# A change to a kernel

A Trainium2 kernel in raw Bass. Each change is traced through the code before it is run; then its result is given, and at the end why.

## The inputs

From the reference program:

~~~python
kernel_name = 'mk_seq_preln_d4_jaxref_r8_1ccb7e'
~~~

The reference program's inputs, by name, type and shape:

~~~text
L0_attn_x: float32 [8, 256, 128]
L0_attn_q_w: float32 [128, 128]
L0_attn_q_b: float32 [128]
L0_attn_k_w: float32 [128, 128]
L0_attn_k_b: float32 [128]
L0_attn_v_w: float32 [128, 128]
L0_attn_v_b: float32 [128]
L0_attn_o_w: float32 [128, 128]
L0_attn_o_b: float32 [128]
L0_ffn_w_gate: float32 [352, 128]
L0_ffn_w_up: float32 [352, 128]
L0_ffn_w_down: float32 [128, 352]
L1_attn_W_in: float32 [4, 512, 128]
L1_attn_conv_w: float32 [4, 256, 4]
L1_attn_conv_b: float32 [4, 256]
L1_attn_W_x: float32 [4, 40, 256]
L1_attn_W_dt: float32 [4, 256, 8]
L1_attn_b_dt: float32 [4, 256]
L1_attn_A_log: float32 [4, 256, 16]
L1_attn_Dp: float32 [4, 256]
L1_attn_W_out: float32 [4, 128, 256]
L1_attn_ln_w: float32 [4, 128]
L1_attn_ln_b: float32 [4, 128]
L1_ffn_w1_w: float32 [512, 128]
L1_ffn_w1_s: float32 [512]
L1_ffn_w2_w: float32 [512, 128]
L1_ffn_w2_s: float32 [512]
L1_ffn_h1_w: float32 [512, 512]
L1_ffn_h1_s: float32 [512]
L1_ffn_h2_w: float32 [512, 512]
L1_ffn_h2_s: float32 [512]
L1_ffn_w3_w: float32 [128, 512]
L1_ffn_w3_s: float32 [128]
L2_attn_w_attn: float32 [384, 128]
L2_attn_w_proj: float32 [128, 128]
L2_ffn_gate_w: float32 [8, 128]
L2_ffn_gate_b: float32 [8]
L2_ffn_w1: float32 [8, 512, 128]
L2_ffn_b1: float32 [8, 512]
L2_ffn_w2: float32 [8, 128, 512]
L2_ffn_b2: float32 [8, 128]
L3_attn_A_param: float32 [128]
L3_attn_B_vec: float32 [128]
L3_attn_C_vec: float32 [128]
L3_attn_D_vec: float32 [128]
L3_attn_W_proj: float32 [128, 128]
L3_attn_b_proj: float32 [128]
L3_attn_gamma: float32 [128]
L3_attn_beta: float32 [128]
L3_ffn_W_up: float32 [512, 128]
L3_ffn_W_down: float32 [128, 512]
L3_ffn_W_q: float32 [512, 128]
L3_ffn_keys: float32 [4, 64, 2, 64]
L3_ffn_down_embed: float32 [512, 128]
L3_ffn_up_embed: float32 [512, 128]
~~~

## The kernel

This version passes the check below. Parts that the changes do not touch are left out, as marked.

~~~python
from contextlib import ExitStack
import numpy as np
import concourse.bass as bass
from concourse import mybir
F32 = mybir.dt.float32
BF16 = mybir.dt.bfloat16
I32 = mybir.dt.int32
U32 = mybir.dt.uint32
ALU = mybir.AluOpType
ACT = mybir.ActivationFunctionType
AX = mybir.AxisListType
NT = 16
CH = 256
# ... lines 14 to 18 left out
        self.eng, self.fn, self.deps, self.cost, self.table = eng, fn, deps, cost, table
        self.tok, self.end, self.dma, self.rank, self.before = None, 0.0, None, 0.0, None
# ... lines 21 to 27 left out
class Eng:
    def __init__(self, name, sem, base, each):
        self.name, self.sem, self.n, self.ops, self.seen = name, sem, 0, [], {}
        self.base, self.each, self.t, self.table = base, each, 0.0, None
# ... lines 32 to 40 left out
    def emit(self, op):
# ... lines 42 to 45 left out
        for d in op.deps:
            sem, v = d.tok
            if self.seen.get(sem.name, 0) < v:
                self.seen[sem.name] = v
                self.ops.append(lambda e, sem=sem, v=v: e.wait_ge(sem.sem, v))
        self.t = op.end = start + op.cost
        fn = op.fn
        if op.dma:
# ... lines 54 to 56 left out
            self.ops.append(lambda e: fn(e).then_inc(sem.sem, 16))
        else:
            self.n += 1
            op.tok = (self, self.n)
            self.ops.append(lambda e: fn(e).then_inc(self.sem, 1))
# ... lines 62 to 70 left out
class Line:
    now, all = None, []
    def __init__(self):
        self.q, self.at = {}, {}
    def put(self, op):
        q = self.q.setdefault(op.eng.name, [])
        op.before = q[-1] if q else None
        q.append(op)
        Line.all.append(op)
def merge(lines):
# ... lines 81 to 85 left out
    while left:
# ... lines 87 to 101 left out
        _, ln, name, op = best
# ... lines 103 to 107 left out
        self.t, self.free = t, []
class Place:
    def __init__(self, mem, size, banks, vz=None, ring_sems=None):
        self.mem, self.size, self.banks, self.at, self.k = mem, size, banks, 0, 0
# ... lines 112 to 114 left out
    def get(self, *shape, dt=F32):
        n = 1
        for s in shape:
            n *= s
        words = n if dt != BF16 else (n + 1) // 2
        assert self.at + words <= self.size, (self.at, words, self.size)
        a = self.mem[:, self.at:self.at + words]
        self.at += words + (words & 1)
        if dt != F32:
            a = a.bitcast(dt)
        return shaped(a, shape)
    def bank(self):
        b = self.banks[self.k % len(self.banks)]
        self.k += 1
        return b
# ... lines 130 to 141 left out
        for _ in range(4):
# ... lines 143 to 163 left out
CONST, NCONST = cols([("ident", 128), ("hm", 16), ("ones4", 4, 32), ("ones1", 4, 32), ("tri", 128),
# ... lines 165 to 170 left out
L1F, NL1F = cols([("s1", 4), ("s2", 4), ("h1s", 4), ("h2s", 4), ("w3s", 128)])
L2A, NL2A = cols([("q", 128), ("k", 128), ("v", 128), ("proj", 128)])
MO, NMO = cols([("gw", 8), ("gb", 8), ("b1", 8, 4), ("b2", 128)])
L3A, NL3A = cols([("a", 1), ("b", 1), ("c", 1), ("d", 1), ("proj", 128), ("pb", 128), ("gamma", 128), ("beta", 128)])
L3F, NL3F = cols([("up", 512), ("down", 4, 128), ("q", 512), ("keys", 4, 128), ("de", 512), ("ue", 4, 128)])
def program(nc, ap, upto=99):
    with ExitStack() as ctx:
        def sb(name, shape, dt=F32):
            return ctx.enter_context(nc.sbuf_tensor(name, shape, dt))
        def sem(name):
            return ctx.enter_context(nc.semaphore(name))
        PE = Eng("pe", sem("s_pe"), 0.02, 4.2 / 2400)
        D = Eng("dve", sem("s_dve"), 0.09, 1 / 960)
# ... lines 184 to 191 stand in the diff
        setup = Line()
        Line.all = []
        Line.now = setup
        X = sb("X", [128, NT, 128])
        xin = ap["x"].rearrange("(i p) f -> p i f", p=128)
        packs = {}
        def load_pack(name, spec, n):
            t = sb("w_" + name, [128, n])
            packs[name] = (t, spec, SP.load(t[:, :], ap[name], DmaSem("d_" + name, sem("d_" + name)), nbytes=512 * n))
        load_pack("const", CONST, NCONST)
        x_sem = [DmaSem(f"d_x{i}", sem(f"d_x{i}")) for i in range(4)]
        def load_x(i):
            return SP.load(X[:, 4 * i:4 * i + 4, :], xin[:, 4 * i:4 * i + 4, :], x_sem[i], nbytes=1 << 18)
# ... lines 205 to 211 left out
        for name, spec, n in (("mb", MB, 4 * NMB), ("l1f", L1F, NL1F),
                              ("l2a", L2A, NL2A), ("mo", MO, NMO), ("l3a", L3A, NL3A), ("l3f", L3F, NL3F)):
            load_pack(name, spec, n)
        def w(pack, name, base=0):
            t, spec, _ = packs[pack]
            at, n, shape = spec[name]
            return shaped(t[:, base + at:base + at + n], shape)
        def wt(pack):
            return packs[pack][2]
        ident, hm, tri, bd = (w("const", n) for n in ("ident", "hm", "tri", "bd"))
# ... lines 222 to 227 left out
        wdT = sb("wdT", [128, 3, 128])
        Aneg = sb("Aneg", [128, 4, 32])
        Apow = sb("Apow", [128, 256])
        Wrev = sb("Wrev", [128, 256])
        asg = sb("asg", [128, 12])
        banks = [Bank(ctx.enter_context(nc.psum_tensor(f"ps{i}", [128, 512], F32))) for i in range(8)]
        def ring_sems(name):
            return [DmaSem(f"d_{name}{i}", sem(f"d_{name}{i}")) for i in range(RING)]
        def place(name, size, bk):
# ... lines 237 to 244 stand in the diff
            done[c] = last[T] = [t]
        t_mh = P(lambda e: e.memset(mhalf[:, :], -0.5), n=2)
        t_on = P(lambda e: e.memset(onesF[:, :], 1.0), n=256)
        t_xsp = {}
        for M in Ms:
# ... lines 250 to 256 stand in the diff
            n = nb * 16
            x3 = x.rearrange("p (b k) -> p b k", k=16)
            am, sc, inv = (T.get(nb) for _ in range(3))
            t = D(lambda e: e.tensor_reduce(am, x3, AX.X, ALU.max, apply_absolute_value=True), dep, n=n)
            t1 = D(lambda e: e.tensor_scalar(sc, am, 1.0 / 6.0, 1e-12, ALU.mult, ALU.max), t, n=nb)
            t = D(lambda e: e.reciprocal(inv, sc), t1, n=nb)
            t = D(lambda e: e.tensor_scalar(inv, inv, 1.0 - 2.0 ** -22, None, ALU.mult), t, n=nb)
            t = D(lambda e: e.tensor_tensor(x3, x3, bc(inv.unsqueeze(2), nb, 16), ALU.mult), t, n=n)
            t2 = D(lambda e: e.tensor_single_scalar(tmp.bitcast(I32), x.bitcast(I32), 0x7F800000, ALU.bitwise_and), t, n=n // 2)
            t2 = D(lambda e: e.tensor_scalar(tmp, tmp, 1.0, 1.5 * 2.0 ** 22, ALU.max, ALU.mult), t2, n=n // 2)
            t = D(lambda e: e.tensor_tensor(x, x, tmp, ALU.add), t2, n=n)
            t = D(lambda e: e.tensor_tensor(x, x, tmp, ALU.subtract), t, n=n)
            return D(lambda e: e.tensor_tensor(x3, x3, bc(sc.unsqueeze(2), nb, 16), ALU.mult), t, n=n)
        def setup_ffn0(T):
            T.reset()
            tq = quant(T, wq4, 70, T.get(1120), t_l0f)
            out = []
            for dst, at in ((wgT, 0), (wuT, 384)):
                b = T.bank()
                for i in range(3):
                    n = 128 if i < 2 else 96
                    t = PE(lambda e, b=b, i=i, n=n, at=at: e.transpose(
                        b.t[:, i * 128:i * 128 + n], wq4[0:n, at + i * 128:at + i * 128 + 128], ident[0:n, 0:n]),
                        tq, b.free, wt("const"), n=80)
                t = A(lambda e, b=b, dst=dst: e.copy(dst[:, :], b.t[:, 0:352]), t, n=352)
                b.free = [t]
                out.append(t)
            b = T.bank()
            for i in range(3):
                n = 128 if i < 2 else 96
                t = PE(lambda e, b=b, i=i, n=n: e.transpose(
                    b.t[0:n, i * 128:i * 128 + 128], wq4[:, 768 + i * 128:768 + i * 128 + n], ident), b.free, n=80)
            t1 = A(lambda e, b=b: e.copy(wdT[:, 0:2, :], b.t[:, 0:256].rearrange("p (a b) -> p a b", a=2)), t, n=256)
            t2 = A(lambda e, b=b: e.copy(wdT[0:96, 2, :], b.t[0:96, 256:384]), n=128)
            b.free = [t1, t2]
            return out + [t2]
# ... lines 293 to 298 left out
        def setup_l3a():
# ... lines 300 to 303 left out
            ta = D(lambda e: e.memset(Apow[:, 0:1], 1.0), n=1)
            tw = D(lambda e: e.tensor_tensor(Wrev[:, 255:256], bp, cp, ALU.mult), wt("l3a"), n=1)
            for k in range(8):
                n = 1 << k
                ta = D(lambda e, n=n, k=k: e.tensor_scalar(Apow[:, n:2 * n], Apow[:, 0:n], asg[:, k:k + 1], None, ALU.mult),
                       ta, t, n=n)
# ... lines 310 to 321 left out
        def turn(T, xn, dst, toks, scale=1.0, bias=0.0):
# ... lines 323 to 337 left out
        def X2(c):
            return X[:, 2 * c:2 * c + 2, :]
        def ps2(b):
            return b.t[:, 0:CH].rearrange("p (a b) -> p a b", a=2)
        def row(a):
            return bc(a.unsqueeze(1), 2, 128)
        def add_x(c, b, t, *more):
            t = D(lambda e: e.tensor_tensor(X2(c), ps2(b), X2(c), ALU.add), t, *more, n=CH)
            b.free = [t]
            return t
        def spread_v(T, v, tv, dep):
            v4 = v.rearrange("p i (g j e) -> p i g j e", g=4, j=4)
            return [P(lambda e, j=j: e.tensor_copy(
# ... lines 351 to 353 left out
        def count_spikes(cur, acc, out, t, n):
            t = D(lambda e: e.tensor_scalar(acc, cur, STEPS[0], None, ALU.is_gt), t, n=n // 2)
            for k in range(1, 4):
                to = acc if k < 3 else out
                t = D(lambda e, k=k, to=to: e.scalar_tensor_tensor(to, cur, STEPS[k], acc, ALU.is_gt, ALU.add), t, n=n)
            return t
        def l0_attn(T, c, done):
            T.reset()
            xn, xT = T.get(2, 128), T.get(CH)
# ... lines 363 to 369 stand in the diff
            b = T.bank()
            for i, name in enumerate(("q", "k")):
                t = PE(lambda e, i=i, name=name: e.matmul(b.t[:, i * CH:i * CH + CH], w("l0a", name), xT, start=True, stop=True),
                       tx, b.free, wt("l0a"), n=CH)
            t = [A(lambda e, i=i, name=name: e.activation(cur[:, i, :], b.t[:, i * CH:i * CH + CH], ACT.Identity,
                                                          bias=w("l0a", name + "b")), t, n=CH) for i, name in enumerate(("q", "k"))]
            b.free = t
            tq = count_spikes(cur, acc, qk, t, 512)
            qT, kT = qk[:, 0, :], qk[:, 1, :]
            bv = T.bank()
            for i in range(2):
                t = PE(lambda e, i=i: e.matmul(bv.t[:, i * 128:i * 128 + 128], xT[:, i * 128:i * 128 + 128], w("l0a", "v"),
                                               start=True, stop=True), tx, bv.free, n=128)
            vt, va = xn, T.get(2, 128)
            t = D(lambda e: e.tensor_tensor(vt, ps2(bv), row(w("l0a", "vb")), ALU.add), t, tx, n=CH)
# ... lines 385 to 387 left out
            NK = 6
            km = [T.get(CH, dt=BF16) for _ in range(NK)]
            kfree = [None] * NK
            yT, r = cur[:, 0, :], cur[:, 1, :]
            pfree = [None] * NP
            SC = 1.0 / (16.0 * float(np.sqrt(8.0)))
            nb = T.bank()
            others = [x for x in T.banks if x is not nb]
            count = [0]
            def scores(j):
                out = []
                for g in range(4):
                    h, n = 4 * g + j, count[0]
                    count[0] += 1
                    bk, kk, s = others[n % len(others)], n % NK, n % NP
                    tm = D(lambda e, h=h, kk=kk: e.tensor_scalar(km[kk], kT, hm[:, h:h + 1], None, ALU.mult), tq, kfree[kk], n=CH // 4)
                    for kt in range(2):
                        t = PE(lambda e, bk=bk, kt=kt, kk=kk: e.matmul(
                            bk.t[:, kt * CH:kt * CH + CH], km[kk][:, kt * 128:kt * 128 + 128], qT, start=True, stop=True),
                            tm, bk.free, n=CH // 4)
                    kfree[kk] = t
                    t = A(lambda e, s=s, bk=bk: e.activation(Pr[s], bk.t[:, :], ACT.Exp, scale=SC), t, pfree[s], table="exp")
                    bk.free = [t]
                    out.append((s, t))
                return out
            def pv(j, ps):
                for kt in range(2):
                    for what in range(2):
                        for g in range(4):
                            s, t = ps[g]
                            lhs = T.vz[:, kt, j, 32 * g:32 * g + 32] if what == 0 else ones4[:, j, :]
                            last = PE(lambda e, s=s, lhs=lhs, g=g, what=what, kt=kt: e.matmul(
                                nb.t[32 * g:32 * g + 32, what * CH:what * CH + CH], lhs, Pr[s][:, kt * CH:kt * CH + CH],
                                start=(j == 0 and kt == 0 and what == 0), stop=(j == 3 and kt == 1),
                                skip_group_check=True), t, tvz, nb.free, n=CH // 4)
# ... lines 423 to 425 left out
            prev = scores(0)
            for j in range(4):
                if NP >= 8:
                    nxt = scores(j + 1) if j < 3 else None
                    t = pv(j, prev)
                else:
                    t = pv(j, prev)
                    nxt = scores(j + 1) if j < 3 else None
                prev = nxt
# ... lines 435 to 440 left out
        def l0_ffn(T, c, done, tw):
            T.reset()
            xn, tmp, xT, h, htmp = T.get(2, 128), T.get(CH), T.get(CH), T.get(2, 352), T.get(704)
# ... lines 444 to 448 left out
            for i in range(2):
                bg, bu = T.bank(), T.bank()
                lhs = xT[:, i * 128:i * 128 + 128]
                t1 = PE(lambda e, bg=bg, lhs=lhs: e.matmul(bg.t[:, 0:352], lhs, wgT[:, :], start=True, stop=True), tx, tw, bg.free, n=352)
                t2 = PE(lambda e, bu=bu, lhs=lhs: e.matmul(bu.t[:, 0:352], lhs, wuT[:, :], start=True, stop=True), bu.free, n=352)
                gi = g[i]
                t1 = A(lambda e, gi=gi, bg=bg: e.activation(gi, bg.t[:, 0:352], ACT.Silu), t1, n=352, table="silu")
                bg.free = [t1]
                t2 = D(lambda e, i=i, gi=gi, bu=bu: e.tensor_tensor(h[:, i, :], bu.t[:, 0:352], gi, ALU.mult), t1, t2, n=352)
# ... lines 458 to 477 left out
        R = [TS.get(2, 2, CH) for _ in range(4)]
# ... lines 479 to 482 left out
        def mamba(T, c, done, ready):
# ... lines 484 to 494 left out
            def front(l, t_h):
# ... lines 496 to 547 left out
                tdt = D(lambda e: e.scalar_tensor_tensor(dt, v, 0.0, ex, ALU.max, ALU.add), t)
                tdu = D(lambda e: e.tensor_tensor(dtu, dt, u, ALU.mult), tdt, tu)
# ... lines 550 to 552 left out
                ts = D(lambda e: e.tensor_tensor(R1[64:128, :], XD[64:128, :], S[64:128, :], ALU.subtract), ts, twdt, n=CH)
                ts = D(lambda e: e.tensor_copy(S[64:128, :], R1[64:128, :]), ts, n=CH // 2)
                ts = D(lambda e: e.tensor_tensor(S[96:128, :], R1[96:128, :], S[96:128, :], ALU.subtract), ts, n=CH)
                return tdt, tdu, tu, tz, ts
            def scan(l, tdt, tdu, ts):
# ... lines 558 to 577 left out
                for g in range(8):
# ... lines 579 to 582 left out
                    for k in range(4):
                        at = 4 * g + k
                        t1 = A(lambda e, k=k, r=r, q=q, half=half, l=l, at=at: e.activation(dA[r][:, k, :], R[q][:, half, 0, :], ACT.Exp,
                                                                                 scale=Aneg[:, l, at:at + 1]),
                               tr[q], fA[r], ready, n=336, table="exp")
                    E = P if g in BY_POOL else D
                    t2 = E(lambda e, s=s, q=q, half=half: e.tensor_tensor(G[s], bc(R[q][:, half, 1, :].unsqueeze(1), 4, CH), Br, ALU.mult),
# ... lines 590 to 592 left out
                    t3 = D(lambda e, s=s, r=r: e.tensor_tensor_scan(line(G[s]), line(dA[r]), line(G[s]), 0.0, ALU.mult, ALU.add),
                           t1, t2, n=1024)
                    fA[r] = t3
                    E = D if g in BY_DVE else P
                    t4 = E(lambda e, s=s: e.tensor_tensor(G[s], G[s], Cr, ALU.mult), t3, trep, n=1024)
# ... lines 598 to 609 left out
            def tail(l, t, tu, tz):
# ... lines 611 to 613 left out
                for half in range(2):
                    ty.append(D(lambda e, half=half: e.scalar_tensor_tensor(
                        y[:, half, :], u[:, half, :], m("dp")[:, half:half + 1], yb.t[:, half * CH:half * CH + CH],
                        ALU.mult, ALU.add), t, n=CH))
                yb.free = ty
                t = YZ(lambda e: e.tensor_tensor(y, y, z, ALU.mult), ty, tz)
                b = bank()
                for i in range(2):
                    for k in range(2):
                        t1 = PE(lambda e, b=b, i=i, k=k: e.matmul(b.t[:, i * 128:i * 128 + 128], y[:, k, i * 128:i * 128 + 128],
                                                                  m("wout")[:, k, :], start=k == 0, stop=k == 1), t, b.free, n=128)
                t = D(lambda e, b=b: e.tensor_tensor(Hs, ps2(b), Hs, ALU.add), t1, n=CH)
                b.free = [t]
                return t
            for l in range(4):
                tdt, tdu, tu, tz, ts = front(l, t_h)
                yield
                t = scan(l, tdt, tdu, ts)
                yield
                t_h = tail(l, t, tu, tz)
            t = D(lambda e: e.tensor_tensor(X2(c), X2(c), Hs, ALU.add), t_h, n=CH)
            done_with(T, c, t)
        def l1_ffn(T, c, done):
# ... lines 637 to 644 stand in the diff
                if n < NCH:
                    k = n % NR1
                    tw.append(SP.load(ring[k], ap["l1x"][n], T.ring_sems[k], rfree[k], done, nbytes=512 * 512))
            def used(n, t):
                rfree[n % NR1] = t
                load()
            for _ in range(NR1):
                load()
            tn = norm(T, X2(c), xn, done)
            tx = turn(T, xn, xT, tn)
            tl = []
            gf = [None, None]
            for k in range(4):
                b = T.bank()
                cs = slice(k * 128, k * 128 + 128)
                t1 = PE(lambda e, b=b, cs=cs: e.matmul(b.t[:, 0:CH], ring[0][:, cs], xT, start=True, stop=True),
                        tx, b.free, tw[0], wt("l1f"), n=CH)
                t2 = PE(lambda e, b=b, cs=cs: e.matmul(b.t[:, CH:2 * CH], ring[1][:, cs], xT, start=True, stop=True), tw[1], n=CH)
                if k == 3:
                    used(0, t1)
                    used(1, t2)
                t1 = A(lambda e, b=b, k=k: e.activation(g[k % 2], b.t[:, 0:CH], ACT.Silu, scale=w("l1f", "s1")[:, k:k + 1]),
                       t2, gf[k % 2], n=CH, table="silu")
                t2 = D(lambda e, b=b, k=k: e.scalar_tensor_tensor(ha[:, k, :], b.t[:, CH:2 * CH], w("l1f", "s2")[:, k:k + 1], g[k % 2],
                                                                ALU.mult, ALU.mult), t1, n=CH)
                b.free = [t1, t2]
                gf[k % 2] = t2
                tl.append(t2)
            for src, dst, wn, at in ((ha, hb, "h1", 2), (hb, ha, "h2", 6)):
                nl = []
                for m in range(4):
                    b = T.bank()
                    wm = ring[(at + m) % NR1]
                    for k in range(4):
                        t = PE(lambda e, b=b, k=k, wm=wm, src=src: e.matmul(
                            b.t[:, 0:CH], wm[:, k * 128:k * 128 + 128], src[:, k, :], start=k == 0, stop=k == 3),
                            tl[k], b.free, tw[at + m], n=CH)
                    used(at + m, t)
                    t = A(lambda e, b=b, m=m, wn=wn, dst=dst: e.activation(dst[:, m, :], b.t[:, 0:CH], ACT.Gelu,
                                                                         scale=w("l1f", wn + "s")[:, m:m + 1]), t, n=CH, table="gelu")
                    b.free = [t]
                    nl.append(t)
                tl = nl
            w3 = ring[10 % NR1]
            b, t = by_tiles(T, [ha[:, k, :] for k in range(4)], [w3[:, k * 128:k * 128 + 128] for k in range(4)], [tl, tw[10]])
            t = D(lambda e: e.tensor_tensor(xn, ps2(b), row(w("l1f", "w3s")), ALU.mult), t, n=CH)
            b.free = [t]
            return D(lambda e: e.tensor_tensor(X2(c), X2(c), xn, ALU.add), t, n=CH)
        def l2_attn(T, c, done):
            T.reset()
            xn, xT, qT, kT = T.get(2, 128), T.get(CH), T.get(CH), T.get(CH)
# ... lines 696 to 699 left out
            tx = turn(T, xn, xT, tn)
            def phi(b, n, out, t, free):
                src = b.t[:, 0:n]
                t1 = D(lambda e: e.tensor_scalar(mn[:, 0:n], src, 0.0, None, ALU.min), t, free, n=n)
                t2 = A(lambda e: e.activation(ex[:, 0:n], mn[:, 0:n], ACT.Exp), t1, n=n, table="exp")
                t3 = D(lambda e: e.scalar_tensor_tensor(out, src, 0.0, ex[:, 0:n], ALU.max, ALU.add), t2, n=n)
                b.free = [t3]
                return t3
            b = T.bank()
            t = PE(lambda e, b=b: e.matmul(b.t[:, 0:CH], w("l2a", "q"), xT, start=True, stop=True), tx, b.free, wt("l2a"), n=CH)
            tq = phi(b, CH, qT, t, None)
            b = T.bank()
            t = PE(lambda e, b=b: e.matmul(b.t[:, 0:CH], w("l2a", "k"), xT, start=True, stop=True), b.free, n=CH)
            tk = phi(b, CH, kT, t, tq)
            b = T.bank()
            t = PE(lambda e, b=b: e.matmul(b.t[:, 0:128], xT[:, 0:128], w("l2a", "k"), start=True, stop=True), b.free, n=128)
            tkt = phi(b, 128, kt, t, tk)
            b = T.bank()
            for i in range(2):
                t = PE(lambda e, b=b, i=i: e.matmul(b.t[:, i * 128:i * 128 + 128], xT[:, i * 128:i * 128 + 128], w("l2a", "v"),
                                                    start=True, stop=True), b.free, n=128)
            tv = A(lambda e, b=b: e.copy(vv, ps2(b)), t, n=CH)
            b.free = [tv]
            tvz = spread_v(T, vv, tv, [done, T.vz_free])
            b = T.bank()
            PE(lambda e, b=b: e.matmul(b.t[:, 0:128], kt, vv[:, 0, :], start=True, stop=True), tkt, tv, b.free, n=128)
            t = PE(lambda e, b=b: e.matmul(b.t[:, 128:256], kt, onesF[:, 0:128], start=True, stop=True), t_on, n=128)
            t1 = D(lambda e, b=b: e.tensor_tensor(Sb, b.t[:, 0:128], bd, ALU.mult), t, n=128)
            tS = D(lambda e, b=b: e.tensor_tensor(Zb, b.t[:, 128:256], bd, ALU.mult), n=128)
            b.free = [tS]
            nd = T.bank()
            num, den = nd.t[:, 0:CH], nd.t[:, CH:2 * CH]
            others = [x for x in T.banks if x is not nd]
# ... lines 733 to 739 stand in the diff
            pf = [None] * NP
            count = [0]
            def scores(j):
                out = []
                for pair in range(2):
                    n = count[0]
                    count[0] += 1
                    b, s = others[n % len(others)], n % NP
                    for i in range(2):
                        h, r = 4 * (2 * pair + i) + j, (2 * n + i) % NK
                        tm = A(lambda e, r=r, h=h: e.activation(kmr[r], kT, ACT.Identity, scale=hm[:, h:h + 1]), tk, kf[r], n=CH)
                        for ti in range(2):
                            ts = slice(ti * 128, ti * 128 + 128)
                            t = PE(lambda e, b=b, r=r, i=i, ts=ts, ti=ti: e.matmul(
                                b.t[:, i * CH + ti * 128:i * CH + ti * 128 + 128], kmr[r][:, ts], qT[:, ts], start=True, stop=True),
                                tm, tq, b.free, n=128)
                        kf[r] = t
                    p4 = Pr[s].rearrange("p a b c -> p (a b) c")
                    t = D(lambda e, b=b, p4=p4: e.tensor_tensor(p4, b.t[:, :].rearrange("p (a b) -> p a b", a=4),
                                                                bc(tri.unsqueeze(1), 4, 128), ALU.mult), t, pf[s])
                    b.free = [t]
                    out += [(s, i, t) for i in range(2)]
                return out
            def pv(j, ps):
                for ti in range(2):
                    for g in range(4):
                        s, i, t = ps[g]
                        PE(lambda e, s=s, i=i, g=g, ti=ti: e.matmul(
                            num[32 * g:32 * g + 32, ti * 128:ti * 128 + 128], T.vz[:, ti, j, 32 * g:32 * g + 32],
                            Pr[s][:, i, ti, :], start=False, stop=j == 3, skip_group_check=True), t, tvz, n=32)
                for g in range(4):
                    s, i, t = ps[g]
                    last = PE(lambda e, s=s, i=i, g=g: e.matmul(den[32 * g:32 * g + 32, :], ones1[:, j, :],
                                                                Pr[s][:, i, :, :].rearrange("p a b -> p (a b)"),
                                                                start=False, stop=j == 3, skip_group_check=True), n=64)
                    pf[s] = last
                return last
            prev = scores(0)
            for j in range(4):
                nxt = scores(j + 1) if j < 3 else None
                t = pv(j, prev)
                prev = nxt
            T.vz_free = t
            t = D(lambda e: e.tensor_scalar(mn, den, 1e-6, None, ALU.add), t, n=CH)
            t = D(lambda e: e.reciprocal(ex, mn), t, n=1500)
            t = D(lambda e: e.tensor_tensor(xT, num, ex, ALU.mult), t, n=CH)
            nd.free = [t]
            b, t = by_tiles(T, [xT], [w("l2a", "proj")], t)
            return add_x(c, b, t)
        def l2_ffn(T, c, done):
            T.reset()
            xn, xT = T.get(2, 128), T.get(CH)
            lg, m8, ix = T.get(2, 8), T.get(2, 8), T.get(2, 8, dt=U32)
            ixf, mk = T.get(2, 1), T.get(2, 8)
            mT = T.get(CH)
            hd = [T.get(4, CH) for _ in range(2)]
            hfree = [None, None]
            def load(n):
                k = n % RING
                return SP.load(ring[k], ap["mox"][n // 2][:, n % 2 * 512:n % 2 * 512 + 512], T.ring_sems[k], rfree[k], done,
                               nbytes=512 * 512)
            ring, rfree = [T.get(512) for _ in range(RING)], [None] * RING
            tl = [load(n) for n in range(RING)]
            tn = norm(T, X2(c), xn, done)
            tx = turn(T, xn, xT, tn)
            b = T.bank()
            for i in range(2):
                t = PE(lambda e, b=b, i=i: e.matmul(b.t[:, i * 8:i * 8 + 8], xT[:, i * 128:i * 128 + 128], w("mo", "gw"),
                                                    start=True, stop=True), tx, b.free, wt("mo"), n=64)
            t = D(lambda e, b=b: e.tensor_tensor(lg, b.t[:, 0:16].rearrange("p (a b) -> p a b", a=2),
                                                 bc(w("mo", "gb").unsqueeze(1), 2, 8), ALU.add), t, n=16)
# ... lines 811 to 821 left out
            ta = add_x(c, b, t, tn)
            for x in range(8):
                hx, w1, w2 = hd[x % 2], ring[2 * x % RING], ring[(2 * x + 1) % RING]
                th = []
                for k in range(4):
# ... lines 827 to 830 left out
                    t = A(lambda e, b=b, x=x, k=k, hx=hx: e.activation(hx[:, k, :], b.t[:, 0:CH], ACT.Relu,
                                                                     bias=w("mo", "b1")[:, x, k:k + 1]), t, hfree[x % 2], n=CH)
# ... lines 833 to 842 left out
                for i in range(2):
                    last = D(lambda e, b=b, i=i, x=x: e.scalar_tensor_tensor(
                        X[:, 2 * c + i, :], b.t[:, i * 128:i * 128 + 128], mk[:, i, x:x + 1], X[:, 2 * c + i, :],
                        ALU.mult, ALU.add), t, ta, n=128)
                ta = last
                b.free = [last]
            return ta
        def l3_attn(T, c, done, tp):
            T.reset()
            xn, xT, xa, sc, gl, r, r2 = T.get(2, 128), T.get(CH), T.get(CH), T.get(CH), T.get(CH), T.get(2, 128), T.get(2, 128)
            tn = norm(T, X2(c), xn, done)
            tx = turn(T, xn, xT, tn)
            txb = P(lambda e: e.tensor_tensor(xn, xn, row(w("l3a", "pb")), ALU.add), tx, tn, wt("l3a"), n=CH)
            t = D(lambda e: e.tensor_tensor(xa, xT, Apow[:, :], ALU.mult), tx, tp, n=CH)
            t = D(lambda e: e.tensor_tensor_scan(sc, bc(onesF[:, 0:1], CH), xa, 0.0, ALU.mult, ALU.add), t, t_on, n=CH)
            t = D(lambda e: e.tensor_tensor(sc, sc, Wrev[:, :], ALU.mult), t, n=CH)
            t = D(lambda e: e.scalar_tensor_tensor(sc, xT, w("l3a", "d"), sc, ALU.mult, ALU.add), t, n=CH)
            t = A(lambda e: e.activation(gl, sc, ACT.Gelu), t, n=CH, table="gelu")
            b, t = by_tiles(T, [gl], [w("l3a", "proj")], t)
            t = D(lambda e: e.tensor_tensor(r, ps2(b), xn, ALU.add), t, txb, n=CH)
            b.free = [t]
            tb = P(lambda e: e.tensor_tensor(X2(c), X2(c), row(w("l3a", "beta")), ALU.add), tn, n=CH)
            t = norm(T, r, r2, t)
            t = D(lambda e: e.tensor_tensor(r2, r2, row(w("l3a", "gamma")), ALU.mult), t, n=CH)
            return D(lambda e: e.tensor_tensor(X2(c), X2(c), r2, ALU.add), t, tb, n=CH)
# ... lines 868 to 875 stand in the diff
            ixu = fl.bitcast(U32)
            al, s8, nm = T.get(4, 64), T.get(4, 8), T.get(4)
            e64, msk = al, xn.rearrange("p a (b c) -> p (a b) c", c=64)
            rinv, sm = T.get(4), T.get(4)
            w5 = T.get(1)
            tn = norm(T, X2(c), xn, done)
            tx = turn(T, xn, xT, tn)
            tq = []
            for m in range(0, 4, 2):
                b = T.bank()
                for i in range(2):
                    t = PE(lambda e, b=b, m=m, i=i: e.matmul(b.t[:, i * CH:i * CH + CH], w("l3f", "q")[:, (m + i) * 128:(m + i) * 128 + 128],
                                                             xT, start=True, stop=True), tx, b.free, wt("l3f"), n=CH)
# ... lines 889 to 928 stand in the diff
                a4 = al.rearrange("p h (a b) -> p h a b", a=8)
                t = [D(lambda e, h=h: e.tensor_tensor(a4[:, h], bc(t8[:, h, :].unsqueeze(2), 8, 8),
                                                      bc(t8[:, 4 + h, :].unsqueeze(1), 8, 8), ALU.add), tt, n=64) for h in range(4)]
                ts8 = [D(lambda e, h=h: e.max(s8[:, h, :], al[:, h, :]), t[h], n=64) for h in range(4)]
                tnm = D(lambda e: e.tensor_scalar(nm, s8[:, :, 0], -1.0, None, ALU.mult), ts8, n=4)
                t1 = D(lambda e: e.tensor_tensor(msk, al, bc(s8[:, :, 7:8], 4, 64), ALU.is_ge), ts8, tx, n=256)
                t2 = D(lambda e: e.tensor_tensor(e64, al, bc(nm.unsqueeze(2), 4, 64), ALU.add), tnm, t1, n=256)
                t2 = A(lambda e: e.activation(e64, e64, ACT.Exp), t2, n=256, table="exp")
                t2 = D(lambda e: e.tensor_tensor(e64, e64, msk, ALU.mult), t1, t2, n=256)
                t3 = D(lambda e: e.tensor_reduce(sm, e64, AX.X, ALU.add), t2, n=256)
                tri_ = D(lambda e: e.reciprocal(rinv, sm), t3, n=4)
# ... lines 940 to 997 stand in the diff
                  lambda T, c, d: l3_attn(T, c, d, t_p), lambda T, c, d: l3_ffn(T, c, d)]
        def job(T, c, a, b):
            Line.now = lines[T]
            for n in range(a, min(b, upto)):
                done_with(T, c, stages[n](T, c, [done[c], last[T]]))
            if b == 8:
                SP.load(xout[:, 2 * c:2 * c + 2, :], X2(c), out_sem, done[c])
        def blocks(T, c):
            for k in range(c, NS, NM):
                yield from mamba(T, k, [done[k], last[T]], [t_A, t_xsp[T]])
        def on(T, gen, n):
            Line.now = lines[T]
            for _ in range(n):
# ... lines 1011 to 1023 stand in the diff
                    if what[0] == "a":
                        first[int(what[1])] = True
            i = n % NM
            c, k = i + parts[i] // 4 * NM, parts[i] % 4
            n += 1
            if c >= NS:
                continue
            if parts[i] == 0:
                assert first[c]
                if upto > 2:
                    on(Ms[i], gen[Ms[i]], 1)
            assert k < 3 or c + NM >= NS or first[c + NM]
            if upto > 2:
                on(Ms[i], gen[Ms[i]], 2)
            parts[i] += 1
            ready[c] = k == 3
        merge([setup] + list(lines.values()))
        block = ctx.enter_context(nc.Block())
        @block.sync
        def _(e):
# ... lines 1044 to 1046 left out
        def _(e):
            PE.play(e)
        @block.vector
        def _(e):
            D.play(e)
        @block.scalar
        def _(e):
            A.play(e)
        @block.gpsimd
        def _(e):
# ... lines 1057 to 1075 left out
def pack(spec, n, parts):
    a = np.zeros((128, n), np.float32)
    for name, v in parts.items():
        at, m, _ = spec[name]
# ... lines 1080 to 1136 left out
    keys = g("L3_ffn_keys")
# ... lines 1138 to 1158 left out
~~~

## The check

Each version is built for the chip and then run in the instruction-level simulator with its race detector on. The run must end, and the outputs must be finite and agree with the reference within bounds. A version can fail by a data race, a semaphore race, a deadlock, NaN or inf, wrong values, a read of memory that it has not written, or a refusal by the build. The simulator fills memory that was never written with NaN and refuses most reads of bytes that still belong to an earlier tile.

## Change 1, to the kernel above

~~~diff
--- before.py
+++ after.py
@@ -184,8 +184,8 @@
         A = Eng("act", sem("s_act"), 0.12, 1 / 1200)
         P = Eng("pool", sem("s_pool"), 0.10, 2.1 / 960)
         SP = Eng("sp", None, 0.05, 0.0)
-        RING = 5
-        NM = 3
+        RING = 3
+        NM = 2
         NG, NA, NB, NC = 6, 2, 1, 1
         MS, MP = 4 * CH * (NB + NC + NA + NG + 4), 3248
         MSIZE = MS + NM * MP
@@ -237,8 +237,7 @@
             return Place(sb(name, [128, size]), size, bk, sb(f"{name}_vz", [128, 2, 4, 128]), ring_sems(name))
         TS = Place(mem[:, 0:MS], MS, [])
         Ms = [Place(mem[:, MS + i * MP:MS + (i + 1) * MP], MP, banks[i:i + 1]) for i in range(NM)]
-        T1 = place("o1", 5560, banks[3:5])
-        T2 = place("o2", 5560, banks[5:8])
+        Ts = [place(f"o{i}", 4528, banks[2 + 2 * i:4 + 2 * i]) for i in range(3)]
         def bc(a, *shape):
             return a.broadcast_to([128, *shape])
         def done_with(T, c, t):
@@ -250,7 +249,7 @@
             M.xsp, M.hs = M.get(2, 260), M.get(2, 128)
             t_xsp[M] = P(lambda e, M=M: e.memset(M.xsp, 0.0), n=520)
         t_vz = {}
-        for T in (T1, T2):
+        for T in Ts:
             t_vz[T] = P(lambda e, T=T: e.memset(T.vz[:, :, :, :], 0.0), n=1024)
         t_sel = P(lambda e: e.tensor_copy(sel[:, :, :], shaped(selc, (8, 128))), t_sl, n=1024)
         def quant(T, x, nb, tmp, dep):
@@ -363,7 +362,7 @@
             tn = norm(T, X2(c), xn, done)
             tob = P(lambda e: e.tensor_tensor(X2(c), X2(c), row(w("l0a", "ob")), ALU.add), tn, wt("l0a"), n=CH)
             tx = turn(T, xn, xT, tn)
-            NP = 6
+            NP = 4
             Pr = [T.get(512) for _ in range(NP)]
             cur, qk = T.get(2, CH), T.get(2, CH, dt=BF16)
             acc = Pr[NP - 1].rearrange("p (a b) -> p a b", a=2)
@@ -637,8 +636,8 @@
             T.reset()
             xn, xT = T.get(2, 128), T.get(CH)
             ha, hb = T.get(4, CH), T.get(4, CH)
-            g = [T.get(CH) for _ in range(2)]
-            NCH, NR1 = 11, 4
+            g = [T.get(CH)] * 2
+            NCH, NR1 = 11, 3
             ring, rfree, tw = [T.get(512) for _ in range(NR1)], [None] * NR1, []
             def load():
                 n = len(tw)
@@ -733,7 +732,7 @@
             PE(lambda e: e.matmul(num[:, 128:256], Sb, qT[:, 128:256], start=True, stop=False, skip_group_check=True),
                tS, t1, tq, nd.free, n=128)
             PE(lambda e: e.matmul(den[:, 128:256], Zb, qT[:, 128:256], start=False, stop=False, skip_group_check=True), n=128)
-            NK, NP = 4, 4
+            NK, NP = 2, 3
             kmr = [T.get(CH) for _ in range(NK)]
             kf = [None] * NK
             Pr = [T.get(2, 2, 128) for _ in range(NP)]
@@ -868,8 +867,8 @@
         def l3_ffn(T, c, done):
             T.reset()
             xn, xT = T.get(2, 128), T.get(CH)
-            qT, sim = T.get(4, CH), [T.get(512) for _ in range(2)]
-            Em = T.get(4, 512)
+            qT, sim, acc = T.get(4, CH), T.get(512), T.get(512)
+            Em = [T.get(512) for _ in range(2)]
             sd = T.get(512)
             wT = sd.rearrange("p (a b) -> p a b", a=4)
             t8, fl = T.get(8, 8), T.get(4, 8)
@@ -889,40 +888,24 @@
                 t = A(lambda e, b=b, m=m: e.copy(qT[:, m:m + 2, :], b.t[:, :].rearrange("p (a b) -> p a b", a=2)), t)
                 b.free = [t]
                 tq.append(t)
-            tsim = []
-            for i in range(2):
-                cs = slice(i * 128, i * 128 + 128)
-                b = T.bank()
-                for m in range(4):
-                    t = PE(lambda e, b=b, m=m, cs=cs: e.matmul(b.t[:, m * 128:m * 128 + 128], qT[:, m, cs], w("l3f", "keys")[:, m, :],
-                                                               start=True, stop=True), tq, b.free, n=128)
-                tqf = t
-                t = A(lambda e, b=b, i=i: e.copy(sim[i], b.t[:, :]), t)
-                b.free = [t]
-                tsim.append(t)
-            up, tu = qT, []
-            for m in range(0, 4, 2):
-                b = T.bank()
-                for i in range(2):
-                    t = PE(lambda e, b=b, m=m, i=i: e.matmul(b.t[:, i * CH:i * CH + CH], w("l3f", "up")[:, (m + i) * 128:(m + i) * 128 + 128],
-                                                             xT, start=True, stop=True), b.free, n=CH)
-                t = A(lambda e, b=b, m=m: e.activation(up[:, m:m + 2, :], b.t[:, :].rearrange("p (a b) -> p a b", a=2), ACT.Silu),
-                      t, tqf, table="silu")
-                b.free = [t]
-                tu.append(t)
             b5 = T.bank()
             others = [x for x in T.banks if x is not b5]
             oi = [0]
             def bank():
                 oi[0] += 1
                 return others[oi[0] % len(others)]
-            sfree = None
-            efree = pfree = None
+            sfree = pfree = afree = None
+            efree = [None, None]
             for i in range(2):
                 cs = slice(i * 128, i * 128 + 128)
-                t = tsim[i]
-                ws = sim[i]
-                s3 = sim[i].rearrange("p (a b) -> p a b", a=8)
+                b = bank()
+                for m in range(4):
+                    t = PE(lambda e, b=b, m=m, cs=cs: e.matmul(b.t[:, m * 128:m * 128 + 128], qT[:, m, cs], w("l3f", "keys")[:, m, :],
+                                                               start=True, stop=True), tq, b.free, n=128)
+                tqf = t
+                t = A(lambda e, b=b: e.copy(sim, b.t[:, :]), t, pfree)
+                b.free = [t]
+                s3 = sim.rearrange("p (a b) -> p a b", a=8)
                 tt = [D(lambda e, g=g, s3=s3: e.max(t8[:, g, :], s3[:, g, :]), t, pfree, n=64) for g in range(8)]
                 ti = [D(lambda e, g=g, s3=s3: e.max_index(ixu[:, g, :], t8[:, g, :], s3[:, g, :]), tt[g], n=64) for g in range(4)]
                 tf = D(lambda e: e.tensor_scalar(fl, ixu, 8.0, None, ALU.is_ge), ti, n=32)
@@ -940,58 +923,69 @@
                 t3 = D(lambda e: e.tensor_tensor(e64, e64, bc(rinv.unsqueeze(2), 4, 64), ALU.mult), tri_, n=256)
                 p4 = e64.rearrange("p h (a b) -> p (h a) b", b=8)
                 tp = D(lambda e: e.tensor_tensor(p4, p4, bc(fl.rearrange("p a b -> p (a b)").unsqueeze(2), 32, 8), ALU.mult), t3, tf, n=256)
-                tE = []
-                for h in range(4):
-                    sx, sy = s3[:, h, 0:8], s3[:, 4 + h, :]
-                    S = sd.rearrange("p (a b) -> p a b", a=8)
-                    t = P(lambda e, S=S, sx=sx, sy=sy: e.tensor_tensor(S, bc(sx.unsqueeze(2), 8, 64), bc(sy.unsqueeze(1), 8, 64), ALU.add),
-                          tt, sfree)
-                    t4 = A(lambda e, h=h: e.activation(Em[:, h, :], sd, ACT.Exp, bias=nm[:, h:h + 1]), t, tnm, efree, table="exp")
-                    t5 = D(lambda e, h=h: e.scalar_tensor_tensor(Em[:, h, :], sd, s8[:, h, 7:8], Em[:, h, :],
-                                                                      ALU.is_ge, ALU.mult), t4)
-                    sfree = t5
-                    tE.append(t5)
                 b = bank()
                 tD = PE(lambda e, b=b, cs=cs: e.matmul(b.t[:, :], xT[:, cs], w("l3f", "de"), start=True, stop=True), b.free)
                 pc = e64.rearrange("p a b -> p (a b)")
                 t = D(lambda e, b=b: e.tensor_scalar(pc, pc, b.t[:, 511:512], None, ALU.mult), tD, tp, n=256)
                 t = A(lambda e: e.activation(pc, pc, ACT.Silu), t, n=256, table="silu")
-                t5 = D(lambda e: e.tensor_reduce(w5, pc, AX.X, ALU.add), t, n=256)
-                ta = []
+                tw5 = D(lambda e: e.tensor_reduce(w5, pc, AX.X, ALU.add), t, n=256)
+                S = sd.rearrange("p (a b) -> p a b", a=8)
                 for h in range(4):
-                    t = D(lambda e, b=b, h=h: e.scalar_tensor_tensor(Em[:, h, :], b.t[:, :], rinv[:, h:h + 1], Em[:, h, :],
-                                                                     ALU.mult, ALU.mult), tE[h], tD, tri_)
-                    t = A(lambda e, h=h: e.activation(Em[:, h, :], Em[:, h, :], ACT.Silu), t, table="silu")
-                    ta.append(t)
+                    Eh = Em[h % 2]
+                    sx, sy = s3[:, h, 0:8], s3[:, 4 + h, :]
+                    t = P(lambda e, sx=sx, sy=sy: e.tensor_tensor(S, bc(sx.unsqueeze(2), 8, 64), bc(sy.unsqueeze(1), 8, 64), ALU.add),
+                          tt, sfree)
+                    t = A(lambda e, Eh=Eh, h=h: e.activation(Eh, sd, ACT.Exp, bias=nm[:, h:h + 1]), t, tnm, efree[h % 2], n=600, table="exp")
+                    sfree = D(lambda e, Eh=Eh, h=h: e.scalar_tensor_tensor(Eh, sd, s8[:, h, 7:8], Eh, ALU.is_ge, ALU.mult), t)
+                    t = D(lambda e, Eh=Eh, b=b, h=h: e.scalar_tensor_tensor(Eh, b.t[:, :], rinv[:, h:h + 1], Eh, ALU.mult, ALU.mult),
+                          sfree, tD, tri_)
+                    t = A(lambda e, Eh=Eh: e.activation(Eh, Eh, ACT.Silu), t, table="silu")
                     if h == 3:
-                        b.free = [t]
-                p1 = P(lambda e, ws=ws: e.tensor_tensor(ws, Em[:, 0, :], Em[:, 1, :], ALU.add), ta[1], tE, ti)
-                p2 = D(lambda e: e.tensor_tensor(Em[:, 2, :], Em[:, 2, :], Em[:, 3, :], ALU.add), ta[2], ta[3])
-                p3 = D(lambda e, ws=ws: e.tensor_tensor(ws, ws, Em[:, 2, :], ALU.add), p1, p2)
-                efree = p3
-                t = D(lambda e, ws=ws: e.tensor_tensor(ws[:, 511:512], ws[:, 511:512], w5, ALU.add), p3, t5, n=1)
-                pfree = t
+                        b.free = [tw5, t]
+                    if h == 0:
+                        t0 = t
+                    elif h == 1:
+                        t1 = P(lambda e: e.tensor_tensor(acc, Em[0], Em[1], ALU.add), t0, t, afree)
+                        efree = [t1, t1]
+                    else:
+                        t1 = P(lambda e, Eh=Eh: e.tensor_tensor(acc, acc, Eh, ALU.add), t1, t)
+                        efree[h % 2] = t1
+                t = D(lambda e: e.tensor_tensor(acc[:, 511:512], acc[:, 511:512], w5, ALU.add), t1, tw5, n=1)
+                pfree = [t, ti]
                 b = bank()
                 for k in range(4):
-                    t1 = PE(lambda e, b=b, k=k, ws=ws: e.transpose(b.t[:, k * 128:k * 128 + 128], ws[:, k * 128:k * 128 + 128], ident), t, b.free, n=80)
-                t2 = A(lambda e, b=b: e.copy(wT, b.t[:, :].rearrange("p (a b) -> p a b", a=4)), t1, tE)
+                    t1 = PE(lambda e, b=b, k=k: e.transpose(b.t[:, k * 128:k * 128 + 128], acc[:, k * 128:k * 128 + 128], ident), t, b.free, n=80)
+                afree = t1
+                t2 = A(lambda e, b=b: e.copy(wT, b.t[:, :].rearrange("p (a b) -> p a b", a=4)), t1, sfree)
                 b.free = [t2]
                 for k in range(4):
-                    PE(lambda e, k=k, cs=cs, i=i: e.matmul(b5.t[:, i * 128:i * 128 + 128], up[:, k, cs], w("l3f", "down")[:, k, :],
-                                                           start=k == 0, stop=False), tu, b5.free, n=128)
+                    t = PE(lambda e, k=k, i=i: e.matmul(b5.t[:, i * 128:i * 128 + 128], wT[:, k, :], w("l3f", "ue")[:, k, :],
+                                                        start=k == 0, stop=False, skip_group_check=True), t2, b5.free, n=128)
+                sfree = t
+            up, tu = qT, []
+            for m in range(0, 4, 2):
+                b = bank()
+                for i in range(2):
+                    t = PE(lambda e, b=b, m=m, i=i: e.matmul(b.t[:, i * CH:i * CH + CH], w("l3f", "up")[:, (m + i) * 128:(m + i) * 128 + 128],
+                                                             xT, start=True, stop=True), b.free, n=CH)
+                t = A(lambda e, b=b, m=m: e.activation(up[:, m:m + 2, :], b.t[:, :].rearrange("p (a b) -> p a b", a=2), ACT.Silu),
+                      t, tqf, table="silu")
+                b.free = [t]
+                tu.append(t)
+            for i in range(2):
                 for k in range(4):
-                    t = PE(lambda e, k=k, i=i: e.matmul(b5.t[:, i * 128:i * 128 + 128], wT[:, k, :], w("l3f", "ue")[:, k, :],
-                                                        start=False, stop=k == 3), t2, n=128)
-                sfree = t
+                    t = PE(lambda e, k=k, i=i: e.matmul(b5.t[:, i * 128:i * 128 + 128], up[:, k, i * 128:i * 128 + 128],
+                                                        w("l3f", "down")[:, k, :], start=False, stop=k == 3, skip_group_check=True),
+                           tu, n=128)
             return add_x(c, b5, t)
         t_A = setup_mamba()
         t_p = setup_l3a()
-        t_w = setup_ffn0(T2)
+        t_w = setup_ffn0(Ts[2])
         out_sem = DmaSem("d_out", sem("d_out"))
         xout = ap["out"].rearrange("(i p) f -> p i f", p=128)
-        lines = {T: Line() for T in (*Ms, T1, T2)}
-        last = {T1: [], T2: [t_w]}
-        last.update({M: [t_sel, t_w] for M in Ms})
+        lines = {T: Line() for T in Ms + Ts}
+        last = {T: [t_sel, t_w] if T in Ms else [] for T in Ms + Ts}
+        last[Ts[2]] = [t_w]
         done = [[t_x[c // 2]] for c in range(NS)]
         stages = [lambda T, c, d: l0_attn(T, c, d), lambda T, c, d: l0_ffn(T, c, d, t_w), None,
                   lambda T, c, d: l1_ffn(T, c, d), lambda T, c, d: l2_attn(T, c, d), lambda T, c, d: l2_ffn(T, c, d),
@@ -1011,13 +1005,12 @@
                 next(gen, None)
         pre, post = (0, 2), (3, 8)
         gen = {M: blocks(M, i) for i, M in enumerate(Ms)}
-        ORDER1 = "a0 a2 a4 a6 b0 b2 b4 b6"
-        ORDER2 = "a1 a3 a5 a7 b1 b3 b5 b7"
-        todo = {T1: ORDER1.split(), T2: ORDER2.split()}
+        ORDER = "a0 a3 a6 b0 b3 b6, a1 a4 a7 b1 b4 b7, a2 a5 b2 b5"
+        todo = {T: what.split() for T, what in zip(Ts, ORDER.split(","))}
         ready, first, parts = [False] * NS, [False] * NS, [0] * NM
         n = 0
         while any(todo.values()):
-            for T in (T1, T2):
+            for T in Ts:
                 while todo[T] and (todo[T][0][0] == "a" or ready[int(todo[T][0][1])]):
                     what = todo[T].pop(0)
                     job(T, int(what[1]), *(pre if what[0] == "a" else post))
~~~

### Trace

1. Hunks in order.
 - RING 5→3, NM 3→2: DMA ring semaphores per place, and mamba places.
 - T1/T2 become three places Ts, each of 4528 words and two banks: 2-3, 4-5, 6-7.
 - The vz memset loops over Ts.
 - l0_attn: NP 6→4.
 - l1_ffn: `g = [T.get(CH)] * 2`, NR1 4→3.
 - l2_attn: `NK, NP = 2, 3`, which covers kmr and Pr.
 - l3_ffn allocation: one sim, a new acc, two Em buffers.
 - l3_ffn body: per-i sim, a merged h loop, and `ue` products before `down` products in bank b5.
 - Job setup: lines, last and t_w use Ts[2].
 - Orders: three lists.

2. RING, NM, banks. Mamba places take `banks[i:i + 1]`, i = 0, 1. Ts take 2:4, 4:6 and 6:8, so the eight banks are disjoint. Large buffers change from 2·(5560+1024)+3·3248 = 22912 words to 3·(4528+1024)+2·3248 = 23152, which is +240 words or 960 bytes per partition. The growth is small and the full total cannot be formed from the printed lines. Nothing is found here.

3. Orders. With NS = 8, the lists give a0 a3 a6, a1 a4 a7 and a2 a5, so every chunk has one "a" job, and all "a" jobs run on the first pass. `assert first[c]` and `first[c + NM]` hold. The part loop takes chunks 0, 2, 4, 6 and 1, 3, 5, 7, and the b lists rise within each place. No job waits for ever.

4. l0_attn with NP = 4. `if NP >= 8` is false, as it was with 6, so `pv(j, prev)` comes before `scores(j + 1)`. scores(0) fills slots 0 to 3, and pv(0) precedes the refills. The four slots suffice provided pfree is set in the omitted tail of pv, which the diff does not alter. acc shares Pr[3]; the Exp into Pr[3] follows a PE product that needs `tm`, which waits on tq. Closed.

5. l1_ffn ring with NR1 = 3. Chunks 0, 1, 2 load first. At k = 3, used(0) and used(1) load 3 and 4 into slots 0 and 1. h1 reads chunk 2 in slot 2, then used(2) loads 5; m = 1 reads chunk 3 in `ring[3 % 3]`, slot 0. h2 starts with chunk 6 in slot 0. used(7) loads chunk 10 into slot 1, and `ring[10 % NR1]` is slot 1 with tw[10] present. Three ring semaphores match three slots. The ring closes.

6. l1_ffn g. Are the two list entries distinct? `[T.get(CH)] * 2` repeats one view, so g[0] and g[1] are the same bytes. The write is `e.activation(g[k % 2], ...)` with deps `t2, gf[k % 2]`; the read is the D product ending `g[k % 2], ALU.mult, ALU.mult`.
 - k = 0: A writes g; D reads it; gf[0] = D0.
 - k = 1: A waits on PE's t2 and gf[1] = None, then writes the same bytes. PE at k = 1 waits on the other bank's free list, which does not contain D0.
 - k = 2: A waits on gf[0] = D0, and the bank gives D0 again; D1, the last reader, is not waited for.
 - k = 3: A waits on D1, not D2.

 ACT and DVE are separate streams, ordered only by semaphores, as the Trainium skill's overview of the architecture states. The write at k = 1 is therefore unordered against the D0 read. A wait from another line might happen to cover one instance, but three windows per chunk over eight chunks would all need that. This is a data race on the printed edges.

7. l2_attn slots. kmr with NK = 2: r = (2n+i) % 2 = i, and each A write waits on kf[r], set after the matmuls that read it. That closes.
 Pr with NP = 3: the driver is `prev = scores(0)`, then `nxt = scores(j + 1)` before `t = pv(j, prev)`. scores(0) uses n = 0, 1 and so slots 0, 1. scores(1) uses n = 2, 3 and so slots 2 and 0. Is the second write into slot 0 held until pv(0) has read it? The D write takes `pf[s]`, and `pf[s] = last` is set only inside pv. pv(0) has not yet been traced, so pf[0] is None.
 The D write for n = 3 waits only on its own score product, while pv(0) stands behind that product on PE. pv(0) waits on the tokens of n = 0 and n = 1. Hence D overwrites Pr[0] while PE is reading it for j = 0, with no edge either way. With four slots scores(1) used 2 and 3, so the old count was exact. For a middle trip, j = 1, scores(2) uses n = 4, 5 and slots 1, 2: slot 2 holds scores(1)'s n = 2 block, unread until pv(1). The pattern repeats through scores(3), n = 6, 7.
 Here the later D write needs a PE product queued before pv, so it cannot have been made to follow pv by its own dependencies. This second race is firmer than the first.

8. l3_ffn buffers. Allocation is 256+256+1024+512+512+1024+512+64+32+256+32+4+4+4+2 = 4494 of 4528 words, without any use by the omitted helpers.
 sim: the copy of i = 1 waits on pfree = [t, ti]; t follows Pool's last add, hence the last S read.
 sd: each S write waits on sfree, the D product after the Exp; across i it is the last `ue` matmul that read wT.
 Em: h = 2 waits on the h = 1 Pool add through efree[0], and h = 3 on the same add.
 acc: the first add waits on afree, the transposes. Pool operands are all SBUF. The single other bank is freed by `[tw5, t]` after its last reader. These close.

9. b5. The `ue` product has `start=k == 0` on columns 0:128 for i = 0, then again on 128:256 for i = 1; only afterwards do the `down` products add with `start=False`. The Trainium skill's PSUM page says that a first matmul clears written-bits over the whole 2 KiB bank on its quadrants. The start of i = 1 thus clears the bits of columns 0:128, and the first `down` product of i = 0 overwrites instead of adding. Half of each chunk loses its `ue` term. The old code finished i = 0 before starting i = 1. This is a finite value error.

10. Weighing. There are three faults. l1_ffn's shared g and l2_attn's three Pr slots are unordered accesses met during the run, in stages before l3_ffn. The b5 error is certain in its effect but is seen only in the compared output. The race detector should stop the run first, most likely at g in l1_ffn and otherwise at Pr in l2_attn. The forecast is a data race, with wrong values as the fallback.

Verdict before the run: it fails with a data race (chance of passing: 2 in 100).

### Result

The version failed with a data race.

~~~text
RaceCondition: Single-core race (core 0)
WRITE(o0) without proper synchronization with prior op READ(o0) which is DVE instruction #1208, but this WRITE is only synchronized with DVE instructions through #1204.
Prior Instruction I-10458 : DVE TensorScalarPtr wait:S[s_act]>=1001 out=[dt.float32@o0_set+768:[[4528, 128], [1, 256]]] in=[dt.float32@ps2_set+256:[[512, 128], [1, 256]], dt.float32@w_l1f_set+5:[[144, 128], [1, 1]], dt.float32@o0_set+2560:[[4528, 128], [1, 256]]] op0=AluOpType.mult reverse0=False op1=AluOpType.mult reverse1=False apply_transpose=False is_tensor_scalar_addr=False is_scalar_tensor_tensor=True is_tensor_tensor_scan=False negate_second_output=False  update:S[s_dve]++1
Current Instruction I-15934 : ACT Activation wait:S[s_pe]>=1839 out=[dt.float32@o0_set+2560:[[4528, 128], [1, 256]]] in=[dt.float32@ps3_set:[[512, 128], [1, 256]], 0, dt.float32@w_l1f_set+2:[[144, 128], [1, 1]], 0] func=ActivationFunctionType.Silu  update:S[s_act]++1
~~~

## Trying a fix

Step 6 found this at k = 2: ACT writes g at o0+2560 with scale w_l1f+2, while DVE #1208, the k = 1 product with w_l1f+5, reads it. ACT is covered only through #1204. Steps 7 and 9 name two further faults, also mended.

~~~diff
--- before.py
+++ after.py
@@ -668,5 +668,5 @@
                                                                 ALU.mult, ALU.mult), t1, n=CH)
                 b.free = [t1, t2]
-                gf[k % 2] = t2
+                gf = [t2, t2]
                 tl.append(t2)
             for src, dst, wn, at in ((ha, hb, "h1", 2), (hb, ha, "h2", 6)):
@@ -776,6 +776,6 @@
             prev = scores(0)
             for j in range(4):
+                t = pv(j, prev)
                 nxt = scores(j + 1) if j < 3 else None
-                t = pv(j, prev)
                 prev = nxt
             T.vz_free = t
@@ -961,5 +961,5 @@
                 for k in range(4):
                     t = PE(lambda e, k=k, i=i: e.matmul(b5.t[:, i * 128:i * 128 + 128], wT[:, k, :], w("l3f", "ue")[:, k, :],
-                                                        start=k == 0, stop=False, skip_group_check=True), t2, b5.free, n=128)
+                                                        start=i == 0 and k == 0, stop=False, skip_group_check=True), t2, b5.free, n=128)
                 sfree = t
             up, tu = qT, []
~~~

Every Silu now waits for the latest reader of the single g. In l2_attn, pv sets pf before scores refills a slot, so three slots serve. In b5 one start clears the bank, and i = 1 overwrites its clear columns, so both ue sums survive. No words are added, whereas a second g would need at least 4608 of 4528. The new order adds no circular wait. The risk left lies in unprinted lines that use the smaller rings and places. Chance of passing: 85 in 100.

The patched version passed the check.

The pass confirms that the patched version is free of the reported race and gives right values; it was not run on a chip. It cures the `g` fault by adding the missing wait and keeps the smaller buffers. In `l2_attn` it gives up queueing `scores(j + 1)` ahead of `pv(j, prev)`. The hunks for `Pr` and `b5` were not tested alone, so the run does not prove that each was needed.

## Why change 1 failed

Engines run in parallel and only semaphores order them, as the Trainium skill's overview says, so a write to a shared buffer must wait for its last reader. Before the change, two distinct buffers made one token per parity sufficient. On a chip `g` could be overwritten before DVE reads it, so harm is possible there; not run.

The trace in hindsight. The forecast of a data race was right, and so was its likeliest place. Step 6 decided it: its k = 2 line, "D1, the last reader, is not waited for", is the reported pair. The result settles that step's doubt whether some other wait might cover the pair: for k = 2 none does. On the printed edges its k = 1 and k = 3 pairs lack a wait in the same way; neither is reported, and for k = 3 the run does not show whether another wait covers it.

The sums hold: 22912 and 23152 words in step 2, 4494 of 4528 in step 8. Step 4 rested on left-out lines for `pfree`.

Step 7's unordered write to `Pr[0]` and step 9's cleared written-bits follow from the printed code, but the failing run stopped before showing either. The patched version mends all three places together, so its pass agrees with these two steps without testing them singly.

To carry over. When a change folds rotating buffers into one, check the release tokens too: each write must be ordered after the last read of those bytes, directly or through another wait, and a token kept per parity no longer gives that.
